# A change to a kernel

A Trainium2 kernel in raw Bass. Each change is traced through the code before it is run; then its result is given, and at the end why.

## The inputs

The reference program's inputs, by name, type and shape:

~~~text
L0_attn_x: float32 [8, 512, 128]
L0_attn_W_qkv: float32 [128, 384]
L0_attn_b_qkv: float32 [384]
L0_attn_W_out: float32 [128, 128]
L0_attn_b_out: float32 [128]
L0_ffn_gate_w: float32 [8, 128]
L0_ffn_w1: float32 [8, 512, 128]
L0_ffn_w2: float32 [8, 128, 512]
L0_ffn_w3: float32 [8, 512, 128]
L0_c: float32 [8, 128]
L0_wmod: float32 [128, 768]
~~~

## The kernel

This version passes the check below. Parts that the changes do not touch are left out, as marked.

~~~python
import concourse.bass as bass
from concourse import mybir
from contextlib import ExitStack
F32 = mybir.dt.float32
F32R = mybir.dt.float32r
BF16 = mybir.dt.bfloat16
I32, U32 = mybir.dt.int32, mybir.dt.uint32
ALU = mybir.AluOpType
ACT = mybir.ActivationFunctionType
AX = mybir.AxisListType
NB, L, D = 8, 512, 128
H, DK = 16, 8
T = NB * L
TB = L // 128
NT = T // 128
# ... lines 16 to 21 stand in the diff
EPS = 1e-5
SA, CA, GA, SB_, CB, GB = range(6)
BIG, LOWEST = 1e30, 3e38
S_ROW = HG * DK
PIECES = 6
KROWS = PIECES * DK
QROWS = KROWS + 1
CONSTS, CONST_COLS = {}, 0
for _name, _cols in (("wout", D), ("gate_T", E), ("number", 128), ("before", 128), ("multiple", NT), ("partition", 1), ("bias_v", 1),
                     ("spare_row", NS), ("rank", NT * E)):
    CONSTS[_name] = (CONST_COLS, _cols)
    CONST_COLS += _cols
def clamp_gate(nc, dve, step, gate, sign, mag):
    step(nc.vector.tensor_scalar(sign, gate, 0.0, 2.0, ALU.is_ge, ALU.mult))
    step(nc.vector.tensor_scalar(mag, gate, -1.0, None, ALU.mult))
    step(nc.vector.tensor_tensor(mag, mag, gate, ALU.max))
    step(nc.vector.tensor_scalar(mag, mag, 0.25, None, ALU.max))
    step(nc.vector.scalar_tensor_tensor(gate, sign, -1.0, mag, ALU.add, ALU.mult))
# ... lines 40 to 45 left out
def load_packs(sp, keep, b, g):
    cols, landed = bass.ds(b * L, L), keep["packs_in"][g]
# ... lines 48 to 52 left out
def store_pieces(sp, keep, b):
    cols, done = slice(b * L, (b + 1) * L), keep["stored"][min(b, 2)]
    pairs = ((slice(0, 1), slice(1, 3)), (slice(1, 2), slice(1, 3)), (slice(0, 3, 2), slice(0, 2)))
    for n, both in enumerate(pairs):
        for which, rows in enumerate((keep["k_rows"], keep["q_rows"][0:KROWS])):
            slots = rows.rearrange("(s r) h t -> (r h) s t", r=DK)
            sp.dma_start(slots[:, 2 * n:2 * n + 2, cols],
                         keep["pieces"][:, which, both[which], cols].broadcast_to([128, 2, L])).then_inc(done, 16)
def qkv_phase(nc, io, keep):
    ctx = ExitStack()
    with ctx:
        sb = lambda n, s, d=F32: ctx.enter_context(nc.sbuf_tensor("a_" + n, s, d))
        sem = lambda n: ctx.enter_context(nc.semaphore("a_" + n))
        ps = [ctx.enter_context(nc.psum_tensor(f"a_ps{i}", [128, 512], F32)) for i in range(8)]
        trans_ps, q_ps, k_ps, v_ps = ps[0:2], ps[2:4], ps[4:6], ps[6:8]
# ... lines 68 to 91 left out
        hi_done, rest_done, mid_done, lo_done = sem("hi_done"), sem("rest_done"), sem("mid_done"), sem("lo_done")
# ... lines 93 to 97 left out
        def _(pool):
            v_aug = keep["v_aug"]
            pool.dma_start(keep["above"][:, L - 128:L], io["above"]).then_inc(set_in, 16)
# ... lines 101 to 112 left out
        def _(sp):
            for i in range(NB // 2):
# ... lines 115 to 117 left out
                sp.dma_start(x[:, tiles, :], io["x"][:, tiles, :]).then_inc(x_in[min(i, 2)], 16)
            sp.dma_start(keep["consts"], io["consts"]).then_inc(keep["consts_in"], 16)
            sp.dma_start(keep["bias_out"], io["bias_out"].partition_broadcast(128)).then_inc(keep["consts_in"], 16)
# ... lines 121 to 134 left out
        def _(act):
            act.dma_start(c_T[:], io["c_T"]).then_inc(c_in, 16)
            act.dma_start(wmod[:], io["wmod"]).then_inc(c_in, 16)
            act.dma_start(wqkv[:], io["wqkv"]).then_inc(w_in, 16)
            act.dma_start(bias_qk[:], io["bias_qk"].rearrange("(h r) w -> r h w", r=DK)).then_inc(w_in, 16)
            act.dma_start(ident[:], io["ident"]).then_inc(w_in, 16)
# ... lines 141 to 149 left out
            def modulate(b):
# ... lines 151 to 153 left out
                nc.scalar.activation(hT[:, b % 2, :], trans_ps[b % 2][:], ACT.Identity,
# ... lines 155 to 158 left out
            for b in range(NB):
                par, cols = b % 2, slice(b * L, (b + 1) * L)
                for which, (done, acc) in enumerate(((k_done, k_ps), (q_done, q_ps))):
                    act.wait_ge(done, b + 1)
                    nc.scalar.activation(hi[which][:, cols], acc[par][:], ACT.Identity,
                                         bias=bias_qk[:, 1 - which:2 - which]).then_inc(hi_done, 1)
# ... lines 165 to 175 left out
        def _(dve):
            n = [0]
            def step(ins):
                n[0] += 1
                ins.then_inc(chain, 1)
                dve.wait_ge(chain, n[0])
# ... lines 182 to 199 left out
            def normalize(b):
                if b >= 2:
                    dve.wait_ge(trans_done, b - 1)
                for t in range(TB):
                    at = b * TB + t
                    last = nc.vector.tensor_scalar(norm[:, b % 2, t, :], x[:, at, :], mean_var[:, at, 0:1], root[:, at:at + 1],
                                                   ALU.subtract, ALU.mult)
                last.then_inc(norm_done, 1)
            def batch(b):
# ... lines 209 to 211 left out
                for which, acc in enumerate((k_ps, q_ps)):
                    dve.wait_ge(hi_done, 2 * b + which + 1)
                    nc.vector.scalar_tensor_tensor(rest[:, par, which, :], acc[par][:], bias_qk[:, 1 - which:2 - which],
                                                   hi[which][:, cols], ALU.add, ALU.subtract).then_inc(rest_done, 1)
            def low_parts(b):
                for which in range(2):
                    dve.wait_ge(mid_done, 2 * b + which + 1)
                    nc.vector.tensor_tensor(lo[which][:, b * L:(b + 1) * L], rest[:, b % 2, which, :],
                                            mid[which][:, b * L:(b + 1) * L], ALU.subtract).then_inc(lo_done, 1)
# ... lines 221 to 227 left out
            nc.vector.engine_nop().then_inc(mod_copied, 1)
# ... lines 229 to 247 left out
        def _(pe):
# ... lines 249 to 254 left out
            def transpose_batch(b, par, first):
# ... lines 256 to 258 left out
                for t in range(TB):
                    last = nc.tensor.transpose(trans_ps[par][:, t * 128:(t + 1) * 128],
# ... lines 261 to 293 left out
SLOT_ORDER = "a0 f a1 f t w0 f f c0 c1 w1 f f a2 f w2 f a3 f c2 c3 p0 p1 w3 f".split()
PROJECT_AFTER = 8
def attention_phase(nc, io, keep):
    ctx = ExitStack()
    with ctx:
        sb = lambda n, s, d=F32: ctx.enter_context(nc.sbuf_tensor("b_" + n, s, d))
        sem = lambda n: ctx.enter_context(nc.semaphore("b_" + n))
        pb = lambda n, w: ctx.enter_context(nc.psum_tensor("b_" + n, [128, w], F32))
        v_all, ident, k_own, q_pack, v_aug = (keep[n] for n in ("v_all", "ident", "k_own", "q_pack", "v_aug"))
        sums, recips, den = io["sums"], io["recips"], keep["den"]
# ... lines 304 to 314 left out
        raw_in, hi_done = [sem(f"raw_in{g}") for g in range(G)], sem("hi_done")
        probs = sb("probs", [128, 2, 2, PAIR])
        out_T = keep["out_T"]
# ... lines 318 to 323 left out
        waited = sem("waited")
# ... lines 325 to 344 left out
        def piece(b, g):
            e, kind = bass.ds(b * 2 + g % 2 - 2, 1), g // 2
            return io[("w1_T", "w3_T")[kind]][e].rearrange("e p f -> p e f"), w13_hi[kind][:, e, :], w13_lo[kind][:, e, :]
        def previous(b, t=0, n=TB):
            return bass.ds((b - 1) * TB + t, n)
# ... lines 350 to 359 left out
        def masked_by_pe(parts):
            return all(i == 1 for _, i, _ in parts)
        @block.sync
        def _(sp):
            def load_max(g):
                sp.dma_start(q_pack[KROWS:2 * QROWS:QROWS, g, :, :], neg_max[:, g % 2, :]).then_inc(max_in[g], 16)
            def send_sums(b, g, u):
                sp.dma_start(sums[bass.ds(u * 128, 128), :], out_T[:, g % 2, :]).then_inc(sums_out[g % 2], 16)
            def load_piece(b, g):
                sp.dma_start(raw[:, g:g + 1, :], piece(b, g)[0]).then_inc(raw_in[g], 16)
            def load_sums(b):
                for par in range(2):
                    sp.wait_ge(sums_out[par], 32 * b)
                now = bass.ds((b - 1) * H, H)
                sp.dma_start(den[:], heads[now, DK, :].rearrange("h (e n) -> h e n", e=DK)).then_inc(den_in, 16)
                sp.dma_start(pv, heads[now, 0:DK, :]).then_inc(pv_in, 16)
            def spread_recip(b):
                now = bass.ds((b - 1) * H, H)
# ... lines 378 to 380 left out
                sp.dma_start(recip, recips[now, None, :].broadcast_to([H, DK, L])).then_inc(pv_in, 16)
# ... lines 382 to 410 left out
        def _(dve):
# ... lines 412 to 474 left out
        def _(pe):
            def project(b, k):
# ... lines 477 to 483 left out
                for t in (2 * k, 2 * k + 1):
                    last = nc.tensor.matmul(max_ps[1 - k][:, t % 2 * D:(t % 2 + 1) * D], pv[:, t * 128:(t + 1) * 128],
                                            wout_ga[:, bass.ds(b - 1, 1), :].rearrange("p a c -> p (a c)"), start=True, stop=True)
# ... lines 487 to 551 left out
            nc.tensor.matmul(ab_ps[:, NB * D:(NB + 1) * D], bias_v.broadcast_to([128, 128]), wout, start=True, stop=True)
            for f in range(NF):
                fill(0, 1, 1, f)
                if f < NB:
                    last = nc.tensor.matmul(ab_ps[:, f * D:(f + 1) * D], keep["mod"][:, GA, f:f + 1].broadcast_to([128, 128]), ident[:],
# ... lines 557 to 585 left out
        def _(act):
# ... lines 587 to 590 left out
            def augment(b, g, u):
                if not first(u, 2):
                    act.wait_ge(pv_done, u - 1)
                nc.scalar.activation(v_aug[:, g % 2, :, :, 0:DK],
                                     v_all[:, bass.ds(b * TB, TB), S_ROW * g:S_ROW * (g + 1)]
# ... lines 596 to 608 left out
            def high_part(b, g):
                act.wait_ge(raw_in[g], b * 16)
                nc.scalar.activation(piece(b, g)[1], raw[:, g:g + 1, :], ACT.Copy).then_inc(hi_done, 1)
# ... lines 612 to 634 left out
        def _(pool):
# ... lines 636 to 649 left out
            def low_part(b, g):
                _, hi, lo = piece(b, g)
                pool.wait_ge(hi_done, b * G + g - 3)
                nc.gpsimd.tensor_tensor(lo, raw[:, g:g + 1, :], hi.bitcast(F32), ALU.subtract)
            def add_bias(b):
                now = previous(b)
                nc.gpsimd.tensor_tensor(x1[:, now, :], x1[:, now, :], ga_bias[:, bass.ds(b - 1, 1), :].broadcast_to([128, TB, D]),
# ... lines 657 to 664 left out
            nc.gpsimd.tensor_tensor(ga_bias, wout_ga, bias_out[:, None, :].broadcast_to([128, NB, D]), ALU.mult).then_inc(ga_set, 1)
            pool.wait_ge(ga_set, 1)
            nc.gpsimd.tensor_tensor(wout_ga, wout_ga, wout[:, None, :].broadcast_to([128, NB, D]), ALU.mult).then_inc(ga_set, 1)
# ... lines 668 to 683 left out
def route_phase(nc, io, keep):
    ctx = ExitStack()
    with ctx:
        sb = lambda n, s, d=F32: ctx.enter_context(nc.sbuf_tensor("c_" + n, s, d))
        sem = lambda n: ctx.enter_context(nc.semaphore("c_" + n))
        ps = [ctx.enter_context(nc.psum_tensor(f"c_ps{i}", [128, 512], F32)) for i in range(8)]
        across_ps, trans_ps, gate_ps, slot_ps, inv_ps = ps[0:4], ps[4:6], ps[6:8], ps[6], ps[0]
        proj_ps = trans_ps[0]
        bank_of = lambda b: trans_ps[b % 2 if b < 4 else (b + 1) % 2]
        mod, ident, x1, mean_var, parts, den, pv, recip, wout_ga, ga_bias, consts = (
            keep[n] for n in ("mod", "ident", "x1", "mean_var", "parts", "den", "pv", "recip", "wout_ga", "ga_bias", "consts"))
        w2 = keep["w2"]
        places, h_all = sb("places", [128, T]), sb("h_all", [128, T])
        numbers = sb("numbers", [128, 2, L])
        const = lambda name: consts[:, CONSTS[name][0]:CONSTS[name][0] + CONSTS[name][1]]
        gate_w, number, before_f, multiple, partition, spare_row = (
            const(n) for n in ("gate_T", "number", "before", "multiple", "partition", "spare_row"))
        rank = const("rank").rearrange("p (t e) -> p t e", e=E)
        stats = sb("stats", [128, TB, 6])
        var, root, half = sb("var", [128, NT]), sb("root", [128, NT]), sb("half", [128, NT])
        shift = sb("shift", [128, NT])
        norm, hT = sb("norm", [128, 2, TB, D]), sb("hT", [128, 2, L])
# ... lines 706 to 712 stand in the diff
        base = [sb(f"base{i}", [128, 2 * E]) for i in range(2)]
        pos, pos_int = sb("pos", [128, 2 * NT]), sb("pos_int", [128, 2 * NT], I32)
        tile_int = sb("tile_int", [128, 2 * NT], I32)
        tile_bf, lane_bf = sb("tile_bf", [128, 2 * NT], BF16), sb("lane_bf", [128, 2 * NT], BF16)
        ident_row = sb("ident_row", [128, NS])
        row_part = sb("row_part", [128, 2 * NSP])
        cmp = sb("cmp", [128, NS * E])
        den_in, den_done, recip_out, pv_in = sem("den_in"), sem("den_done"), sem("recip_out"), sem("pv_in")
        across_done, gate_parts_done, parts_done = sem("across_done"), sem("gate_parts_done"), sem("parts_done")
        raw_in, hi_done = sem("raw_in"), sem("hi_done")
        attn_done, proj_done, x1_done = sem("attn_done"), sem("proj_done"), sem("x1_done")
        stats_done, aggr_done = sem("stats_done"), sem("aggr_done")
        chain, var_done, root_done = sem("dve_chain"), sem("var_done"), sem("root_done")
        h_done, trans_done = sem("h_done"), sem("trans_done")
        shift_done, norm_done, scaled = sem("shift_done"), sem("norm_done"), sem("scaled")
        h_out, src_done = sem("h_out"), sem("src_done")
        hT_done, gate_done, logits_done = sem("hT_done"), sem("gate_done"), sem("logits_done")
        diff_done, exp_done = sem("diff_done"), sem("exp_done")
# ... lines 731 to 736 left out
        sums, recips = io["sums"], io["recips"]
        h_rows = io["h_rows"].rearrange("(t p) c -> p t c", p=128)
# ... lines 739 to 751 left out
        def _(sp):
# ... lines 753 to 760 left out
            sp.dma_start(recip, recips[H * LAST:H * NB, None, :].broadcast_to([H, DK, L])).then_inc(pv_in, 16)
            for fb, w in enumerate(w2):
                sp.dma_start(w[:, :, D:2 * D].bitcast(F32), io["w2_T"][:, :, fb, :].rearrange("e p c -> p e c")).then_inc(raw_in, 16)
            for b in range(NB):
                sp.wait_ge(h_done, b + 1)
                sp.dma_start(h_rows[:, TB * b:TB * (b + 1), :], h[:, TB * b:TB * (b + 1), :]).then_inc(h_out, 16)
            sp.wait_ge(h_out, 16 * NB)
        @block.scalar
        def _(act):
# ... lines 770 to 774 left out
            def copy_logits(b):
                act.wait_ge(gate_done, b + 1)
                nc.scalar.activation(logits[:, TB * b:TB * (b + 1), :].rearrange("p t e -> p (t e)"),
# ... lines 778 to 801 left out
            nc.scalar.activation(number_wide, number[:, :, None].broadcast_to([128, 128, 16]), ACT.Copy).then_inc(wide_done, 1)
            nc.scalar.activation(place_wide, number[:, 1:2 * NT + 1, None].broadcast_to([128, 2 * NT, NSP]), ACT.Copy).then_inc(wide_done, 1)
            act.wait_ge(raw_in, 16 * len(w2))
            for w in w2:
                nc.scalar.activation(w[:, :, 0:D], w[:, :, D:2 * D].bitcast(F32), ACT.Copy).then_inc(hi_done, 1)
# ... lines 807 to 809 left out
            def widen(i):
                nc.scalar.activation(hot[i][:, :, 0, :], tile_bf[:, GROUP * i:GROUP * (i + 1), None].broadcast_to([128, GROUP, NSP]),
# ... lines 812 to 817 left out
            widen(0)
            widen(1)
            by_part(0)
            widen(2)
            by_part(1)
            widen(3)
            by_part(2)
            by_part(3)
            for i in range(2):
                act.wait_ge(diff_done, i + 1)
                nc.scalar.activation(expd[i][:], diff[i][:], ACT.Exp).then_inc(exp_done, 1)
        @block.gpsimd
        def _(pool):
            for a in (*scan, *base, ones):
                last = nc.gpsimd.memset(a[:], 1.0 if a is ones else 0.0)
            last.then_inc(zeroed, 1)
            pool.wait_ge(pv_in, 32)
# ... lines 835 to 843 stand in the diff
                for _ in range(n):
                    nc.tensor.matmul(bank[:], ones[:], ones[:, None, :].broadcast_to([128, 4, 128]), start=True, stop=True)
            def across(banks, part):
                for b in range(NB):
                    last = nc.tensor.matmul(banks[b // 4][:, b % 4 * D:(b % 4 + 1) * D],
                                            mod[:, part, b:b + 1].broadcast_to([128, 128]), ident[:], start=True, stop=True)
                return last
            across(across_ps[0:2], CB).then_inc(across_done, 1)
            across(across_ps[2:4], SB_).then_inc(across_done, 1)
            def project_last():
                pe.wait_ge(attn_done, 1)
                pe.wait_ge(hT_done, 3)
                for t in range(TB):
                    last = nc.tensor.matmul(proj_ps[:, t * D:(t + 1) * D], pv[:, t * 128:(t + 1) * 128], wout_ga[:, LAST, :],
                                            start=True, stop=True)
                last.then_inc(proj_done, 1)
            def transpose_batch(b, par, first):
# ... lines 861 to 866 left out
                keep_warm(bank_of(b), 8 if b == 0 else 2)
# ... lines 868 to 884 left out
                    for par in range(2):
                        stage(b + par, par, b == 0)
            pe.wait_ge(h_done, NB)
            across(across_ps[2:4], GB).then_inc(gate_parts_done, 1)
            pe.wait_ge(hT_done, NB)
            keep_warm(trans_ps[0], 10)
            pe.wait_ge(chosen_done, 1)
            nc.tensor.matmul(slot_ps[:, 0:NT * E], before[:], chosen[:], start=True, stop=True)
            nc.tensor.matmul(slot_ps[:, NT * E:2 * NT * E], ones[:], chosen[:], start=True, stop=True).then_inc(within_done, 1)
            keep_warm(trans_ps[0], 36)
            for i in range(4):
                if i:
                    keep_warm(trans_ps[0], 4)
                pe.wait_ge(lanes_done, i + 1)
                pe.wait_ge(by_part_done, i + 1)
                pe.wait_ge(by_place_done, i + 1)
                for j in range(GROUP):
# ... lines 902 to 907 stand in the diff
            def step(ins):
                n[0] += 1
                ins.then_inc(chain, 1)
                dve.wait_ge(chain, n[0])
            def residual_last():
                dve.wait_ge(proj_done, 1)
                nc.vector.tensor_tensor(x1[:, LAST_TILES, :], proj_ps[:].rearrange("p (t c) -> p t c", c=D), x1[:, LAST_TILES, :],
                                        ALU.add).then_inc(x1_done, 1)
                dve.wait_ge(x1_done, 1)
                for t in range(TB):
                    last = nc.vector.bn_stats(stats[:, t, :], x1[:, TB * LAST + t, :])
                last.then_inc(stats_done, 1)
                dve.wait_ge(stats_done, 1)
                for t in range(TB):
                    last = nc.vector.bn_aggr(mean_var[:, TB * LAST + t, :], stats[:, t, :])
                last.then_inc(aggr_done, 1)
                dve.wait_ge(aggr_done, 1)
# ... lines 925 to 931 left out
            def normalize(b):
                for t in range(TB):
                    at = TB * b + t
                    last = nc.vector.tensor_scalar(norm[:, 1, t, :], x1[:, at, :], mean_var[:, at, 0:1], root[:, at:at + 1],
                                                   ALU.subtract, ALU.mult)
                step(last)
            def second_norm(b):
                tiles = slice(TB * b, TB * (b + 1))
                of_batch = lambda banks: banks[b // 4][:, None, b % 4 * D:(b % 4 + 1) * D].broadcast_to([128, TB, D])
# ... lines 941 to 947 left out
            nc.vector.tensor_copy(number_bf[:], number)
            nc.vector.tensor_copy(before[:], before_f)
# ... lines 950 to 969 left out
            wide = lambda a: a[:, :, None].broadcast_to([128, NT, E])
            tt, ts = nc.vector.tensor_tensor, nc.vector.tensor_scalar
            def first_of(hot, values, m):
                step(nc.vector.reduce_max(m, values, AX.X))
                step(tt(tmp[:], values, wide(m), ALU.is_equal))
                step(tt(tmp[:], tmp[:], rank, ALU.mult))
                step(nc.vector.reduce_max(pick[:], tmp[:], AX.X))
                step(tt(hot, tmp[:], wide(pick), ALU.is_equal))
            first_of(one_hot[0][:], logits[:], top[0][:])
            step(nc.vector.scalar_tensor_tensor(tmp2[:], one_hot[0][:], -3e38, logits[:], ALU.mult, ALU.add))
            first_of(one_hot[1][:], tmp2[:], top[1][:])
# ... lines 981 to 987 left out
            for k in range(5):
                step(tt(tiles_of(1 - at, 0), tiles_of(at, 0), tiles_of(at, 1 << k), ALU.add))
# ... lines 990 to 992 left out
            step(tt(by_tile, counts[:, :, None].broadcast_to([128, E, NT]), multiple[:, None, :].broadcast_to([128, E, NT]), ALU.is_gt))
            step(nc.vector.reduce_sum(base[0][:, E:2 * E], by_tile, AX.X))
            for k in range(3):
                step(tt(base[(k + 1) % 2][:, E:2 * E], base[k % 2][:, E:2 * E], base[k % 2][:, E - (1 << k):2 * E - (1 << k)], ALU.add))
            first_tile = base[1][:, E - 1:2 * E - 1]
            place = scan[1 - at][:, PAD:PAD + NT, :]
            step(tt(place, slot_ps[:, 0:NT * E].rearrange("p (t e) -> p t e", e=E), tiles_of(at, 1), ALU.add))
            step(nc.vector.scalar_tensor_tensor(place, first_tile[:, None, :].broadcast_to([128, NT, E]), 128.0, place, ALU.mult, ALU.add))
            for k in range(2):
                step(tt(tmp[:], one_hot[k][:], place, ALU.mult))
                step(nc.vector.reduce_sum(pos[:, NT * k:NT * (k + 1)], tmp[:], AX.X))
            step(nc.vector.tensor_copy(pos_int[:], pos[:]))
            step(ts(tile_int[:], pos_int[:], 7, None, ALU.arith_shift_right))
            step(ts(pos_int[:], pos_int[:], 127, None, ALU.bitwise_and))
            nc.vector.tensor_copy(tile_bf[:], tile_int[:]).then_inc(slots_done, 1)
            step(nc.vector.tensor_copy(lane_bf[:], pos_int[:]))
            def lane_one_hot(i):
                nc.vector.tensor_tensor(lanes[i], number_wide, lane_bf[:, None, 16 * i:16 * i + 16].broadcast_to([128, 128, 16]),
                                        ALU.is_equal).then_inc(lanes_done, 1)
            def tile_one_hot(i):
                dve.wait_ge(tile_wide_done, i + 1)
                nc.vector.tensor_tensor(hot[i][:, :, 0, :], hot[i][:, :, 0, :],
                                        number_bf[:, None, 0:NSP].broadcast_to([128, GROUP, NSP]), ALU.is_equal).then_inc(hot_done, 1)
            def times_place(i):
                dve.wait_ge(by_part_done, i + 1)
                nc.vector.tensor_tensor(hot[i][:, :, 0, :], hot[i][:, :, 0, :], place_wide[:, GROUP * i:GROUP * (i + 1), :],
                                        ALU.mult).then_inc(by_place_done, 1)
            dve.wait_ge(wide_done, 2)
            for i in range(4):
                lane_one_hot(i)
                tile_one_hot(i)
# ... lines 1024 to 1034 stand in the diff
            step(ts(keep["expert_of"][:], ident_row[0:1, :], -1.0, None, ALU.add))
            dve.wait_ge(inv_done, 1)
            place_no, part_no = (row_part[:, NSP * i:NSP * i + NS] for i in range(2))
            step(nc.vector.tensor_copy(row_part[:], inv_ps[:, 0:2 * NSP]))
            step(nc.vector.scalar_tensor_tensor(ident_row[:], place_no, 128.0, part_no, ALU.mult, ALU.add))
            step(ts(ident_row[:], ident_row[:], -128.0, 0.0, ALU.add, ALU.max))
            step(ts(part_no, ident_row[:], float(T), -float(T), ALU.is_ge, ALU.mult))
            step(tt(keep["src"][:], ident_row[:], part_no, ALU.add))
# ... lines 1043 to 1048 stand in the diff
        sb = lambda n, s, d=F32: ctx.enter_context(nc.sbuf_tensor("d_" + n, s, d))
        sem = lambda n: ctx.enter_context(nc.semaphore("d_" + n))
        ps = [ctx.enter_context(nc.psum_tensor(f"d_ps{i}", [128, 512], F32)) for i in range(8)]
        gate_ps, up_ps, y_ps, hT_ps, gT_ps = ps[0:2], ps[2:4], ps[4:6], ps[6], ps[7]
        ident, x1, parts, w13_hi, w13_lo, w2 = (keep[n] for n in ("ident", "x1", "parts", "w13_hi", "w13_lo", "w2"))
        src, dst, expert_of, route_w = (keep[n] for n in ("src", "dst", "expert_of", "route_w"))
        h, h_in = keep["h_ring"], keep["h_in"]
        h_hi, h_lo = sb("h_hi", [128, 2, 128], F32R), sb("h_lo", [128, 2, 128], F32R)
        silu, g = sb("silu", [128, 2, FF]), sb("g", [128, 2, FF])
        g_hi, g_lo = sb("g_hi", [128, 2, FB, 128], F32R), sb("g_lo", [128, 2, FB, 128], F32R)
        y_low, y = sb("y_low", [128, 2, D]), sb("y", [128, RING, D])
        y_both = [w[:].rearrange("p e f -> p (e f)").bitcast(F32).rearrange("p (t c) -> p t c", c=D) for w in (w13_hi[0], w13_lo[0])]
        table_only = sb("table_only", [128, 1])
        gate_w, ratio, sum_0 = keep["scratch"], sb("ratio", [128, NT]), sb("sum_0", [128, NT])
        y_out = [sem(f"y_out{i}") for i in range(RING)]
        hT_done, h_hi_done, h_lo_done = sem("hT_done"), sem("h_hi_done"), sem("h_lo_done")
        gate_done, up_done, silu_done, g_done = sem("gate_done"), sem("up_done"), sem("silu_done"), sem("g_done")
# ... lines 1066 to 1070 left out
        gates_done, ratio_done, w2_split = sem("gates_done"), sem("ratio_done"), sem("w2_split")
# ... lines 1072 to 1074 left out
        class Tile:
            def __init__(self, body, step):
                self.body, self.step, self.par = body, step, step % 2
                self.n, self.place, self.turn = body * BODY + step, step % RING, body * (BODY // RING) + step // RING
                self.fixed = isinstance(body, int)
            def __add__(self, d):
                return Tile(self.body + (self.step + d) // BODY, (self.step + d) % BODY)
            def exists(self):
                return not self.fixed or 0 <= self.n < NS
            def past(self, k):
                return not self.fixed or self.n >= k
# ... lines 1086 to 1094 left out
        y_view = io["y_rows"][0:2 * T, :].rearrange("(k t p) c -> p k t c", k=2, p=128)
        @block.sync
        def _(sp):
            for i in range(RING):
                sp.wait_ge(y_out[i], 16 * ((NS - i + RING - 1) // RING))
            for b in range(NB):
                for k in range(2):
                    sp.dma_start(y_both[k][:, TB * b:TB * (b + 1), :], y_view[:, k, TB * b:TB * (b + 1), :]).then_inc(both_in[b], 16)
            for b in range(NB):
                sp.wait_ge(out_done, b + 1)
                sp.dma_start(out[:, TB * b:TB * (b + 1), :], x1[:, TB * b:TB * (b + 1), :]).then_inc(stored, 16)
            sp.wait_ge(stored, 16 * NB)
        @block.gpsimd
        def _(pool):
            def gather(n):
                place = n % RING
                pool.indirect_dma_start(h[:, place, :], None, io["h_rows"],
                                        bass.IndirectOffsetOnAxis(ap=src[:, n:n + 1], axis=0)).then_inc(h_in[place], 16)
            def scatter(n):
                place = n % RING
                pool.wait_ge(y_done, n + 1)
                pool.indirect_dma_start(io["y_rows"], bass.IndirectOffsetOnAxis(ap=dst[:, n:n + 1], axis=0),
                                        y[:, place, :], None).then_inc(y_out[place], 16)
            def gate_weights(b):
# ... lines 1119 to 1124 stand in the diff
                    gather(n + RING)
                if n >= 3:
                    scatter(n - 3)
                if n in GATE_AT:
                    gate_weights(GATE_AT.index(n))
            for n in range(NS - 3, NS):
                scatter(n)
        @block.tensor
        def _(pe):
            def transpose_h(i):
                pe.wait_ge(h_in[i.place], i.turn * 16 + 16)
                if i.past(1):
                    pe.wait_ge(h_lo_done, i.n)
                nc.tensor.transpose(hT_ps[:, 0:128], h[:, i.place, :], ident[:]).then_inc(hT_done, 1)
            def up(i, e):
                pe.wait_ge(h_lo_done, i.n + 1)
                if i.past(2):
                    pe.wait_ge(g_done, i.n - 1)
                weights = lambda w: w[:, bass.ds(e, 1), :].rearrange("p a n -> p (a n)")
                hi, lo = h_hi[:, i.par, :], h_lo[:, i.par, :]
                for w, (acc, done) in enumerate(((gate_ps, gate_done), (up_ps, up_done))):
                    nc.tensor.matmul(acc[i.par][:], hi, weights(w13_hi[w]), start=True, stop=False)
                    nc.tensor.matmul(acc[i.par][:], hi, weights(w13_lo[w]), start=False, stop=False)
                    nc.tensor.matmul(acc[i.par][:], lo, weights(w13_hi[w]), start=False, stop=True).then_inc(done, 1)
            def transpose_g(i):
                pe.wait_ge(g_done, i.n + 1)
                if i.past(1):
                    pe.wait_ge(g_lo_done, i.n)
                for fb in range(FB):
                    last = nc.tensor.transpose(gT_ps[:, fb * 128:(fb + 1) * 128], g[:, i.par, fb * 128:(fb + 1) * 128], ident[:])
# ... lines 1155 to 1161 stand in the diff
                for fb in range(FB):
                    both = w2[fb][:, bass.ds(e, 1), :].rearrange("p a n -> p (a n)")
                    high = w2[fb][:, bass.ds(e, 1), 0:D].rearrange("p a n -> p (a n)")
                    if fb == 0:
                        nc.tensor.matmul(y_ps[i.par][:, 0:2 * D], g_hi[:, i.par, fb, :], both, start=True, stop=False)
                    nc.tensor.matmul(y_ps[i.par][:, 0:D], g_lo[:, i.par, fb, :], high, start=False, stop=False)
                    if fb > 0:
                        last = nc.tensor.matmul(y_ps[i.par][:, 0:2 * D], g_hi[:, i.par, fb, :], both, start=False, stop=fb == FB - 1)
# ... lines 1170 to 1175 stand in the diff
                if i.step == 0:
                    known.clear()
                    known[0] = expert(i)
                if (i + 1).exists():
                    transpose_h(i + 1)
                up(i, known[i.step])
                if (i + -2).exists():
                    behind = known[i.step - 2] if i.step >= 2 else expert(i + -2)
                if (i + -1).exists():
                    transpose_g(i + -1)
                if i.step + 1 < BODY and (i + 1).exists():
                    known[i.step + 1] = expert(i + 1)
                if (i + -2).exists():
                    down(i + -2, behind)
            tiles(pe, step)
            transpose_g(last_tile)
            down(last_tile + -1, expert(last_tile + -1))
            down(last_tile, expert(last_tile))
        @block.scalar
        def _(act):
# ... lines 1196 to 1210 left out
            def low_y(i):
# ... lines 1212 to 1214 left out
                nc.scalar.activation(y_low[:, i.par, :], y_ps[i.par][:, D:2 * D], ACT.Copy).then_inc(y_low_done, 1)
            nc.scalar.activation(table_only[:], keep["den"][:, 0:1], ACT.Silu)
            high_h(Tile(0, 0))
            def step(i):
                if (i + 1).exists():
                    high_h(i + 1)
                gate(i)
                if (i + -1).exists():
                    high_g(i + -1)
                if (i + -2).exists():
                    low_y(i + -2)
            tiles(act, step)
            high_g(last_tile)
            low_y(last_tile + -1)
            low_y(last_tile)
            act.wait_ge(ratio_done, 1)
            for b in range(NB):
                act.wait_ge(both_in[b], 32)
                for t in range(TB * b, TB * (b + 1)):
                    last = nc.scalar.activation(y_both[1][:, t, :], y_both[1][:, t, :], ACT.Copy, scale=ratio[:, t:t + 1])
# ... lines 1235 to 1241 stand in the diff
                dve.wait_ge(h_hi_done, i.n + 1)
                if i.past(2):
                    dve.wait_ge(up_done, i.n - 1)
                nc.vector.tensor_tensor(h_lo[:, i.par, :], hT_ps[:, 0:128], h_hi[:, i.par, :].bitcast(F32),
                                        ALU.subtract).then_inc(h_lo_done, 1)
            def multiply(i):
                dve.wait_ge(silu_done, i.n + 1)
                dve.wait_ge(up_done, i.n + 1)
                if i.past(2):
                    dve.wait_ge(gT_done, i.n - 1)
                nc.vector.tensor_tensor(g[:, i.par, :], silu[:, i.par, :], up_ps[i.par][:], ALU.mult).then_inc(g_done, 1)
            def low_g(i):
                dve.wait_ge(g_hi_done, i.n + 1)
                if i.past(2):
                    dve.wait_ge(down_done, i.n - 1)
                nc.vector.tensor_tensor(g_lo[:, i.par, :, :].rearrange("p a c -> p (a c)"), gT_ps[:],
                                        g_hi[:, i.par, :, :].rearrange("p a c -> p (a c)").bitcast(F32),
                                        ALU.subtract).then_inc(g_lo_done, 1)
            def add_y(i):
                dve.wait_ge(y_low_done, i.n + 1)
                if i.past(RING):
                    dve.wait_ge(y_out[i.place], i.turn * 16)
                nc.vector.tensor_tensor(y[:, i.place, :], y_ps[i.par][:, 0:D], y_low[:, i.par, :], ALU.add).then_inc(y_done, 1)
            logits, top, one_hot, diff, expd, tmp, tmp2, pick = (keep[n] for n in
                                                                 ("logits", "top", "one_hot", "diff", "expd", "tmp", "tmp2", "pick"))
            wide = lambda a: a[:, :, None].broadcast_to([128, NT, E])
            tt, ts = nc.vector.tensor_tensor, nc.vector.tensor_scalar
# ... lines 1269 to 1273 left out
            def route_weight(i, part):
                if part == 0:
                    if i == 0:
                        link(nc.vector.scalar_tensor_tensor(tmp2[:], logits[:], -1.0, logits[:], ALU.mult, ALU.max))
                    link(tt(tmp[:], tmp2[:], wide(top[i]), ALU.max))
# ... lines 1279 to 1281 left out
                    link(nc.vector.reciprocal(tmp[:, NT // 2:NT, :], tmp[:, NT // 2:NT, :]))
                elif part == 3:
                    link(nc.vector.scalar_tensor_tensor(tmp[:], diff[i][:], -1.0, tmp[:], ALU.mult, ALU.mult))
                    link(ts(tmp[:], tmp[:], 0.02, None, ALU.is_gt))
                elif part == 4:
                    if i:
                        link(tt(tmp[:], tmp[:], one_hot[0][:], ALU.max))
                    link(ts(tmp[:], tmp[:], -1.0, 1.0, ALU.mult, ALU.add))
                else:
                    link(tt(tmp[:], tmp[:], expd[i][:], ALU.mult))
                    total = pick if i else sum_0
                    link(nc.vector.reduce_sum(total[:], tmp[:], AX.X))
                    nc.vector.reciprocal(route_w[:, i, :], total[:]).then_inc(weight_done, 1)
                    dve.wait_ge(weight_done, i + 1)
                    if i:
                        nc.vector.tensor_tensor(ratio[:], route_w[:, 1, :], sum_0[:], ALU.mult).then_inc(ratio_done, 1)
            low_h(Tile(0, 0))
# ... lines 1299 to 1304 stand in the diff
                if (i + -2).exists():
                    add_y(i + -2)
                if i.fixed and i.n < BODY:
                    route_weight(i.n // 6, i.n % 6)
            tiles(dve, step)
            low_g(last_tile)
            add_y(last_tile + -1)
            add_y(last_tile)
            def add_both(b):
                now = slice(TB * b, TB * (b + 1))
                dve.wait_ge(first_done, b + 1)
                nc.vector.tensor_tensor(y_both[0][:, now, :], y_both[0][:, now, :], y_both[1][:, now, :], ALU.add).then_inc(sum_done, 1)
            def apply_gate(b):
                now = slice(TB * b, TB * (b + 1))
                dve.wait_ge(sum_done, b + 1)
                nc.vector.tensor_tensor(y_both[0][:, now, :], y_both[0][:, now, :], gate_w[:, now, :], ALU.mult).then_inc(gated, 1)
            def residual(b):
# ... lines 1322 to 1332 left out
def build(nc, io, out):
    io["sums"] = nc.dram_tensor("sums", (NB * G * 128, L), F32, kind="Internal").ap()
    k_rows = nc.dram_tensor("k_rows", (KROWS, H, T), BF16, kind="Internal").ap()
    q_rows = nc.dram_tensor("q_rows", (QROWS, H, T), BF16, kind="Internal").ap()
    io["recips"] = nc.dram_tensor("recips", (NB * H, L), F32, kind="Internal").ap()
    io["h_rows"] = nc.dram_tensor("h_rows", (T, D), F32, kind="Internal").ap()
    io["y_rows"] = nc.dram_tensor("y_rows", (2 * T + SLOTS, D), F32, kind="Internal").ap()
    ctx = ExitStack()
    with ctx:
        sb = lambda n, s, d=F32: ctx.enter_context(nc.sbuf_tensor(n, s, d))
        keep = dict(mod=sb("mod", [128, 6, NB]), ident=sb("ident", [128, 128]), den=sb("den", [128, L // DK]),
                    x1=sb("x1", [128, NT, D]), mean_var=sb("mean_var", [128, NT, 2]), scratch=sb("scratch", [128, NT, D]),
                    sums_out=[ctx.enter_context(nc.semaphore(f"sums_out{i}")) for i in range(2)],
                    consts_in=ctx.enter_context(nc.semaphore("consts_in")))
        with nc.sbuf_tensor("pieces", [128, 2, 3, T], BF16) as pieces:
            keep["pieces"] = pieces
        keep.update(w13_hi=[sb(f"w{w}_hi", [128, E, FF], F32R) for w in (1, 3)], w13_lo=[sb(f"w{w}_lo", [128, E, FF], F32R) for w in (1, 3)])
# ... lines 1350 to 1355 left out
        for name in ("wout_ga", "ga_bias"):
            keep[name] = keep[name].rearrange("p (b c) -> p b c", c=D)
        with ExitStack() as attn:
            ab = lambda n, s, d=F32: attn.enter_context(nc.sbuf_tensor(n, s, d))
            keep["out_T"] = ab("out_T", [128, 2, L])
            keep["v_all"] = ab("v_all", [128, NT, D])
            keep.update(k_rows=k_rows, q_rows=q_rows)
            for n, count in (("packs_in", G), ("stored", 3)):
                keep[n] = [attn.enter_context(nc.semaphore(f"{n}{i}")) for i in range(count)]
            keep["k_own"] = ab("k_own", [128, G, HG, L], BF16)
            keep["q_pack"] = ab("q_pack", [128, G, 2, L], BF16)
            keep["v_aug"] = ab("v_aug", [128, 2, TB, HG, 32])
            keep["above"] = ab("above", [128, L])
            keep["ident_bf"], keep["above_bf"] = ab("ident_bf", [128, 128], BF16), ab("above_bf", [128, 128], BF16)
            qkv_phase(nc, io, keep)
            if io.get("stop") == 1:
                return
# ... lines 1373 to 1378 stand in the diff
                    route_w=sb("route_w", [128, 2, NT]))
        keep.update(logits=sb("logits", [128, NT, E]), tmp=sb("tmp", [128, NT, E]), tmp2=sb("tmp2", [128, NT, E]), pick=sb("pick", [128, NT]))
        keep.update({n: [sb(f"{n}{i}", [128, NT, E]) for i in range(2)] for n in ("one_hot", "diff", "expd")},
                    top=[sb(f"top{i}", [128, NT]) for i in range(2)])
        route_phase(nc, io, keep)
        if io.get("stop") == 3:
            return
        expert_phase(nc, io, keep, out)
def layouts(inputs):
    import numpy as np
    a = {k: np.asarray(v) for k, v in inputs.items()}
    rows = lambda m: np.ascontiguousarray(m.reshape(NT, 128, D).transpose(1, 0, 2))
    head_of = (np.arange(128) % S_ROW) // DK
    arrays = {
        "x": np.ascontiguousarray(a["L0_attn_x"]).reshape(T, D),
        "c_T": np.ascontiguousarray(a["L0_c"].T),
        "wmod": a["L0_wmod"],
        "wqkv": a["L0_attn_W_qkv"],
        "bias_qk": np.ascontiguousarray(a["L0_attn_b_qkv"][0:2 * D].reshape(2, D).T),
        "bias_out": a["L0_attn_b_out"],
        "w1_T": np.ascontiguousarray(a["L0_ffn_w1"].transpose(0, 2, 1)),
        "w3_T": np.ascontiguousarray(a["L0_ffn_w3"].transpose(0, 2, 1)),
        "w2_T": np.ascontiguousarray(a["L0_ffn_w2"].transpose(0, 2, 1).reshape(E, FB, 128, D).transpose(0, 2, 1, 3)),
        "ident": np.eye(128, dtype=np.float32),
        "above": (np.triu(np.ones((128, 128)), 1) * -BIG).astype(np.float32),
# ... lines 1404 to 1406 left out
    side_by_side = {
# ... lines 1408 to 1410 left out
        "before": np.triu(np.ones((128, 128)), 1),
# ... lines 1412 to 1419 left out
def kernel(**inputs):
# ... lines 1421 to 1425 left out
    io = {n: nc.dram_tensor("in_" + n, v.shape, mybir.dt.from_np(v.dtype), kind="ExternalInput").ap() for n, v in arrays.items()}
    io["x"] = io["x"].rearrange("(t p) c -> p t c", p=128)
    out = nc.dram_tensor("out_x", (T, D), F32, kind="ExternalOutput").ap()
    build(nc, io, out.rearrange("(t p) c -> p t c", p=128))
    r = run_bass_kernel_spmd(nc, [{"in_" + n: v for n, v in arrays.items()}], core_ids=[0])
    return r.results[0]["out_x"].reshape(NB, L, D)
~~~

## The check

Each version is built for the chip and then run in the instruction-level simulator with its race detector on. The run must end, and the outputs must be finite and agree with the reference within bounds. A version can fail by a data race, a semaphore race, a deadlock, NaN or inf, wrong values, a read of memory that it has not written, or a refusal by the build. The simulator fills memory that was never written with NaN and refuses most reads of bytes that still belong to an earlier tile. The race detector takes semaphore waits and drains, with what follows from them, as order. Queue order serves between TensorE's matmuls and transposes, except in the row-tile case below; on another engine it does not order a compute instruction's write after an earlier compute instruction's read, whatever the distance. It also counts as data races, when nothing orders them, two engines on one PSUM bank and 32-partition quadrant, reads included; two matmuls from different row tiles of one tiling mode into one bank and quadrant; and two Pool instructions in which different Q7 cores both read or both write the same 16 partitions, the cores being counted from each operand's start partition. A wait on an engine's compute instruction covers its earlier compute instructions. Most reads of SBUF or PSUM bytes last written under another tensor's name are refused, padding included.

## Change 1, to the kernel above

~~~diff
--- before.py
+++ after.py
@@ -16,6 +16,7 @@
 G, HG = 4, 4
 E, FF = 8, 512
 RING = 4
+SPLIT_EARLY = 2
 FB = FF // 128
 NS, NSP = 2 * NT + E - 1, 2 * NT + E
 SLOTS = NS * 128
@@ -706,7 +707,7 @@
         h = h_all[:].rearrange("p (t c) -> p t c", c=D)
         logits, top, one_hot, diff, expd, tmp, tmp2, pick = (keep[n] for n in
                                                              ("logits", "top", "one_hot", "diff", "expd", "tmp", "tmp2", "pick"))
-        number_bf, before, ones = sb("number_bf", [128, 128], BF16), sb("before", [128, 128], BF16), sb("ones", [128, 128], BF16)
+        number_bf, before, ones = sb("number_bf", [128, 128], BF16), sb("before", [128, 128], BF16), keep["ones"]
         chosen = sb("chosen", [128, NT * E], BF16)
         PAD = NT // 2
         scan = [sb(f"scan{i}", [128, PAD + NT, E]) for i in range(2)]
@@ -835,9 +836,8 @@
             nc.gpsimd.tensor_tensor(pv, pv, recip, ALU.mult).then_inc(attn_done, 1)
             pool.wait_ge(h_out, 16 * NB)
             pool.wait_ge(src_done, 1)
-            for n in range(RING):
-                pool.indirect_dma_start(keep["h_ring"][:, n, :], None, io["h_rows"],
-                                        bass.IndirectOffsetOnAxis(ap=keep["src"][:, n:n + 1], axis=0)).then_inc(keep["h_in"][n], 16)
+            pool.indirect_dma_start(keep["h_ring"][:, 0, :], None, io["h_rows"],
+                                    bass.IndirectOffsetOnAxis(ap=keep["src"][:, 0:1], axis=0)).then_inc(keep["h_in"][0], 16)
         @block.tensor
         def _(pe):
             def keep_warm(bank, n):
@@ -902,6 +902,7 @@
                     last = nc.tensor.matmul(inv_ps[:, 0:2 * NSP], lanes[i][:, :, j], hot[i][:, j, :, :].rearrange("p s n -> p (s n)"),
                                             start=i == 0 and j == 0, stop=i == 3 and j == GROUP - 1)
             last.then_inc(inv_done, 1)
+            keep_warm(trans_ps[0], 16)
         @block.vector
         def _(dve):
             n = [0]
@@ -1024,11 +1025,6 @@
                 if i:
                     times_place(i - 1)
             times_place(3)
-            step(tt(diff[0][:], logits[:], wide(top[0]), ALU.subtract))
-            nc.vector.engine_nop().then_inc(diff_done, 1)
-            step(tt(diff[1][:], logits[:], wide(top[1]), ALU.subtract))
-            step(ts(diff[1][:], diff[1][:], 0.0, None, ALU.min))
-            nc.vector.engine_nop().then_inc(diff_done, 1)
             e_cmp = cmp[0:1, :].rearrange("p (n e) -> p n e", e=E)
             step(tt(e_cmp, number[0:1, 0:NS, None].broadcast_to([1, NS, E]), first_tile[0:1, None, :].broadcast_to([1, NS, E]), ALU.is_ge))
             step(nc.vector.reduce_sum(ident_row[0:1, :], e_cmp, AX.X))
@@ -1043,6 +1039,14 @@
             nc.vector.engine_nop().then_inc(src_done, 1)
             step(nc.vector.scalar_tensor_tensor(place_no, place_no, 0.0, spare_row[:], ALU.is_equal, ALU.mult))
             step(tt(keep["dst"][:], ident_row[:], place_no, ALU.add))
+            step(tt(diff[0][:], logits[:], wide(top[0]), ALU.subtract))
+            nc.vector.engine_nop().then_inc(diff_done, 1)
+            step(tt(diff[1][:], logits[:], wide(top[1]), ALU.subtract))
+            step(ts(diff[1][:], diff[1][:], 0.0, None, ALU.min))
+            nc.vector.engine_nop().then_inc(diff_done, 1)
+            dve.wait_ge(hi_done, len(w2))
+            for w in w2[0:SPLIT_EARLY]:
+                nc.vector.tensor_tensor(w[:, :, D:2 * D], w[:, :, D:2 * D].bitcast(F32), w[:, :, 0:D].bitcast(F32), ALU.subtract)
 def expert_phase(nc, io, keep, out):
     ctx = ExitStack()
     with ctx:
@@ -1119,6 +1123,8 @@
                 pool.wait_ge(weight_done, 1)
                 nc.gpsimd.tensor_tensor(gate_w[:, TB * b:TB * (b + 1), :], parts[:, b:b + 1, :].broadcast_to([128, TB, D]),
                                         route_w[:, 0, TB * b:TB * (b + 1), None].broadcast_to([128, TB, D]), ALU.mult).then_inc(gates_done, 1)
+            for n in range(1, RING):
+                gather(n)
             for n in range(NS):
                 if n + RING < NS:
                     pool.wait_ge(hT_done, n + 1)
@@ -1155,7 +1161,7 @@
                 last.then_inc(gT_done, 1)
             def down(i, e):
                 if i.fixed and i.n == 0:
-                    pe.wait_ge(w2_split, FB)
+                    pe.wait_ge(w2_split, FB - SPLIT_EARLY)
                 pe.wait_ge(g_lo_done, i.n + 1)
                 if i.past(2):
                     pe.wait_ge(y_done, i.n - 1)
@@ -1170,6 +1176,8 @@
                 last.then_inc(down_done, 1)
             def expert(i):
                 return pe.value_load(expert_of[0:1, bass.ds(i.n, 1)], min_val=0, max_val=E - 1)
+            for _ in range(8):
+                nc.tensor.matmul(y_ps[0][:], keep["ones"][:], keep["ones"][:, None, :].broadcast_to([128, 4, 128]), start=True, stop=True)
             transpose_h(Tile(0, 0))
             known = {}
             def step(i):
@@ -1235,7 +1243,7 @@
                 last.then_inc(first_done, 1)
         @block.vector
         def _(dve):
-            for w in w2:
+            def split_w2(w):
                 nc.vector.tensor_tensor(w[:, :, D:2 * D], w[:, :, D:2 * D].bitcast(F32), w[:, :, 0:D].bitcast(F32), ALU.subtract)\
                     .then_inc(w2_split, 1)
             def low_h(i):
@@ -1299,6 +1307,8 @@
             def step(i):
                 if (i + 1).exists():
                     low_h(i + 1)
+                if i.fixed and i.n < FB - SPLIT_EARLY:
+                    split_w2(w2[SPLIT_EARLY + i.n])
                 multiply(i)
                 if (i + -1).exists():
                     low_g(i + -1)
@@ -1373,6 +1383,7 @@
             attention_phase(nc, io, keep)
             if io.get("stop") == 2:
                 return
+        keep["ones"] = sb("ones", [128, 128], BF16)
         keep.update(h_ring=sb("h_ring", [128, RING, D]), h_in=[ctx.enter_context(nc.semaphore(f"h_in{i}")) for i in range(RING)])
         keep.update(w2=[sb(f"w2_{fb}", [128, E, 2 * D], F32R) for fb in range(FB)], parts=sb("parts", [128, NB, D]),
                     src=sb("src", [128, NS], U32), dst=sb("dst", [128, NS], U32), expert_of=sb("expert_of", [1, NS], I32),
~~~

### Trace

1. Hunks in order.
   - `SPLIT_EARLY = 2` is a new module constant.
   - Route phase: `ones` becomes `keep["ones"]`.
   - Route Pool: four gathers shrink to one, with place 0, `src[:, 0:1]` and `h_in[0]`.
   - Route PE: 16 more `keep_warm` matmuls into `trans_ps[0]` after `inv_done`.
   - Route DVE: the `diff` block moves behind `dst`. Then comes a wait on `hi_done` and the split of `w2[0]` and `w2[1]`.
   - Expert Pool: `gather(n)` for n = 1, 2, 3.
   - Expert PE: the `w2_split` wait drops from 4 to 2, and eight matmuls go into `y_ps[0]`.
   - Expert DVE: the split loop becomes `split_w2`, called in `step`.
   - `build`: `ones` is allocated, [128, 128] BF16.

2. `ones`: who writes it before its readers? Pool runs `for a in (*scan, *base, ones)` with `memset(a[:], 1.0 if a is ones else 0.0)` and `last.then_inc(zeroed, 1)`. The object is the same one that the tuple names, so `a is ones` holds. The memset now writes bytes under the name "ones", and the expert phase reads them under that same name. `keep["ones"]` is set before `route_phase` and lives in the outer stack. Both `[:]` and `[:, None, :]` work on it as on the old handle. Route space is unchanged, while expert space grows by 256 bytes. The route phase also holds `places` and `h_all` at 16 KiB each, which expert does not, so its own tensors (about 21 KiB listed) are the smaller load. This closes.

3. What orders one phase after the previous one? The route ACT writes `expd[i]` and raises `exp_done`, a "c_" semaphore that the expert phase does not name. The expert DVE reads `expd[i]` in `route_weight`. The high halves `w[:, :, 0:D]` were likewise read at once by the old split loop at the head of the expert DVE block. The block's end therefore must complete and order the engines' work. New cross-phase accesses also have the same end of block between them: DVE split writes read by PE.

4. Route Pool: it waits for `h_out` at 128 (16 * 8) and `src_done` at 1, then gathers tile 0. After `src_done` DVE writes `place_no`, `dst`, `diff` and `w2`, and never `src`. Expert Pool then gathers 1, 2, 3 into places 1, 2, 3, raising `h_in[1..3]` to 16. `transpose_h` for tile 0 waits for `h_in[0]` at 16, and tile 1 waits for `h_in[1]` at 16. First loop trip: n = 0 waits for `hT_done` at 1 and gathers tile 4 into place 0, taking `h_in[0]` to 32. Tile 4 has turn 1 and waits for 32. A middle trip, n = 10: it waits for `hT_done` at 11 and gathers tile 14 into place 2. NS is 71, so the last gather is n = 66 for tile 70, place 2.

   Could two gathers share a semaphore in flight? Tile n+4 is issued only after the transpose of tile n, which waited for the full earlier count. The Trainium skill on DMA says only the full increment means that all data has landed, and these waits are for full counts. No place is gathered twice at the start, because the old gathers of 1 to 3 are gone.

5. Route PE tail: `keep_warm(trans_ps[0], 16)` writes bank 4, full width, with start and stop. DVE meanwhile reads `inv_ps`, which is bank 0, under `inv_done`. The earlier `keep_warm(trans_ps[0], 36)` used bank 4 after the last batch work. The later printed DVE and ACT instructions name no `trans_ps`. No two engines meet on a bank.

6. Route DVE, the `diff` block: `logits` and `top` are inputs and stay unwritten after `first_of`. `e_cmp`, `ident_row`, `src` and `dst` use none of `diff`. The first `step` waits for `diff[0]` before the `engine_nop` raises `diff_done` to 1. `diff[1]` takes two steps, then `diff_done` reaches 2. ACT waits for 1 and 2 after all its `widen` and `by_part` work, with nothing behind that DVE needs. Could the delay make a cycle? DVE needs `inv_done`, which needs `by_part_done`, which ACT gives before its exp waits. There is no cycle.

7. Early split: does the `hi_done` wait cover both inputs? ACT waits for `raw_in` at 64, then for each of the four `w` writes `w[:, :, 0:D]` from the raw half with `.then_inc(hi_done, 1)`. That makes 4, equal to `len(w2)`. The SP loads reach DVE through ACT's wait. These copies stand before `widen(0)`, so the wait cannot block.

   The split reads raw and high and overwrites `w[:, :, D:2 * D]` in place with identical geometry. ACT has finished reading the raw half at 4. The two splits touch different tensors, so no same-engine dependency needs a wait. Inputs and output are SBUF, all starting at partition 0. They carry no increment, but the block's end from step 3 lies before PE's later read of `w2[0]` and `w2[1]`.

8. Remaining splits: `FB` is 4, so the condition `i.n < 2` gives `w2[2]` at step 0 and `w2[3]` at step 1. Tensors 0 and 1 are not split twice. `w2_split` reaches 2. PE waits for 2 in `down` of tile 0, which is issued in step 2, so both halves are ready before any matmul of `both`.

   Is there a cycle? DVE step 0 runs `low_h(1)`, then the split, then `multiply(0)`. Step 1 runs `low_h(2)`, which needs `h_hi_done` 3 and `up_done` 1, then the split. PE gives `up(0)` in step 0 and `transpose_h(2)` at the head of step 1, without `down`. PE step 2 needs `g_done` and `h_lo_done` from DVE steps already reachable, then waits for the split. Fixedness of tile 0 is used by the existing `i.n == 0` test, and `route_weight` needs fixed tiles up to n = 11 to cover `i.n // 6` of 1. So trips 0 and 1 run with an integer body.

9. Expert warm matmuls: `y_ps[0]` is bank 4, [128, 512] F32, and each one writes 512 columns from BF16 operands, exactly one bank. No other engine touches bank 4 until `low_y(0)`, after `down(0)`. `down(0)` opens with `start=True` on columns 0 to 255, and the Trainium skill's PSUM page says `first_mm` clears the bank's bits and overwrites. The `g_lo` product then adds on columns 0 to 127. Stale 128s cannot survive in the columns that are read: `low_y` and `add_y` read 0 to 255 only.

10. Weighing: numbers are unchanged, since each low half is computed once from the same operands. The riskiest new access is DVE's unsignalled write of `w2[0]` and `w2[1]` low halves before PE's `down(0)`. It is closed by the end of the route block, and its inputs by `dve.wait_ge(hi_done, len(w2))`. Left-out lines hold the block details, but no printed line points to a fault. The forecast is that the version passes.

Verdict before the run: it passes the check (chance of passing: 88 in 100).

### Result

The version failed with a data race.

~~~text
RaceCondition: Single-core race (core 0)
WRITE(ones) without proper synchronization with prior op READ(out_T) that updates sums_out0 to 256, but this WRITE only waited on sums_out0 >= 240. The prior op is SDMA packets on HWDGE queue of SP (qSPDynamicHW) engines 0,1,2,3,4,5,6,7,8,9,10,11,12,13,14,15 (#291 on engine 0).
Prior Instruction I-1107 :  SP DMACopy wait:S[b_o_copied]>=31 out=[dt.float32@sums_set+1966080:[[512, 128], [1, 512]]] in=[dt.float32@out_T_set:[[1024, 128], [1, 512]]] queue=qSPDynamicHW mode=Copy oob_is_err=True cce_op=AluOpType.bypass single_packet=False ant_dge_precooked=True  update:S[sums_out0]+=16
Current Instruction I-5754 :  PL Memset out=[dt.bfloat16@ones_set:[[128, 128], [1, 128]]] mode=Const constant=16256  update:S[c_zeroed]++1
~~~

## Trying a fix

Pool's memset of `ones` in the route phase may overwrite `out_T` while the SP transfer `send_sums` still reads it. The change allocates `keep["ones"]` first after the `attn` stack closes, so its 256 bytes take the start of the freed `out_T`, in half 0. `send_sums` uses half 0 for g = 0 and 2: two sends of 16 in each of 8 batches, 256 in all. The memset is ordered only after 240, so the last send is open; the end of a block does not wait for this SP transfer. The repair must put the memset behind 256, which is 32 * NB. A wait on Pool does so and leaves every address alone; a place just behind `h_ring` would meet half 1. Printed gathers into `h_ring` follow `src_done`, so they need nothing.

~~~diff
--- before.py
+++ after.py
@@ -830,4 +830,5 @@
         @block.gpsimd
         def _(pool):
+            pool.wait_ge(keep["sums_out"][0], 32 * NB)
             for a in (*scan, *base, ones):
                 last = nc.gpsimd.memset(a[:], 1.0 if a is ones else 0.0)
~~~

The full count 256 shows that every read of half 0 has ended, and `ones` ends 256 bytes into that half's 2048, so `sums_out[1]` is not needed. All sends were issued in the attention phase, so the wait cannot close a cycle, and nothing printed raises the semaphore later. No space is added. What remains is a second fault behind the first one, in the early split or in the 256-byte shift of later tensors. A pass is likely. Chance of passing: 88 in 100.

The patched version passed the check.

The run bears out the cause: with the full count awaited, the race is gone and no second fault shows. It was not run on a chip. This cures the fault. But "The repair must put the memset behind 256" is too strong: allocating `ones` last before `route_phase`, clear of `out_T`, would avoid this race as well. The last uses of the bytes there would have to be checked too. The try also gives `src_done` as the reason that the gathers need no wait. The chain from `src_done` back to the last sends of both halves runs through left-out lines of the route phase. The passing run supports it, but the printed code does not show all of it. The wait also holds back the memsets of `scan` and `base`, giving up their overlap with the last sends.

## Why change 1 failed

The deciding rule is that freed bytes stay in use until the last DMA that reads them has completed. The Trainium skill's DMA page says that completion is known only from the full semaphore count. Before the change `h_ring` lay at the start of these bytes, and its first write follows `pool.wait_ge(h_out, 16 * NB)`, far later than the memset. A chip is exposed too: the memset may replace sums not yet read. Whether timing ever allows it is not run.

The trace in hindsight. Step 2 asked who writes `ones` before its readers, but never whose bytes the new tensor takes or who may still be reading them. Step 3 then leaned on "The block's end therefore must complete and order the engines' work". The work that a block's end completes does not include SP's DMAs. The printed code gave the warning: `keep["ones"] = sb(...)` comes first after the stack that opens with `out_T`, the memset is in Pool's first loop of the route phase, and its first printed wait, `pool.wait_ge(pv_in, 32)`, comes after it. Whether SP waits for its last sends at the end of the attention phase stands in left-out lines; the message settles that no wait for 256 lies before the memset. The patched version puts a wait in front of that loop.

Step 10's "no printed line points to a fault" is false for the same reason. Step 2's "This closes." is false too, since the memset itself was still open. Step 2 is right on space, and the counts NS = 71 in step 4, `hi_done` at 4 in step 7 and `w2_split` at 2 in step 8 hold.

To carry over. When a change puts a tensor on bytes that other tensors have freed, find whose bytes it takes. Then check that its first write is ordered, by its own wait or through other waits, after the full count of every DMA that may still read or write those bytes, and after the engines' last uses of them.
